# A change to a kernel

A Trainium2 kernel in raw Bass. Each change is traced through the code before it is run; then its result is given, and at the end why.

## The inputs

From the reference program:

~~~python
kernel_name = 'mk_gnn_resnorm_d1_gnn_r32_1f46d2'
_drawn_inputs = setup_inputs
def setup_inputs(seed: int=0):
    np.random.seed(seed)
    _w = jnp.asarray
    def _rec_inputs():
        import jax
        import jax.numpy as jnp
        _gk = jax.random.key(seed)
        x = -0.0003713 + 1 * jax.random.normal(jax.random.fold_in(_gk, 1), (50000, 128), jnp.float32)
        _s = jax.random.randint(jax.random.fold_in(_gk, 2), (25000,), 0, 50000, jnp.int32)
        _d = jax.random.randint(jax.random.fold_in(_gk, 3), (25000,), 0, 50000, jnp.int32)
        _loop = jnp.arange(50000, dtype=jnp.int32)
        src = jnp.concatenate([_s, _d, _loop])
        dst = jnp.concatenate([_d, _s, _loop])
        _o = jnp.argsort(dst, stable=True)
        src = src[_o]
        dst = dst[_o]
        return (x, src, dst)
    x, src, dst = _rec_inputs()
    def _L0_gnn_setup():
        import jax, jax.numpy as jnp
        import numpy as np
        NUM_NODES = 3125
        NUM_EDGES = 50000
        IN_DIM = 128
        OUT_DIM = 128
        key = jax.random.key(seed)
        k_x, k_e, k_ws, k_bs, k_wn, k_bn = jax.random.split(key, 6)
        bound = 1.0 / np.sqrt(IN_DIM)
        return {'x': jax.random.normal(k_x, (NUM_NODES, IN_DIM), dtype=jnp.float32), 'W_self': jax.random.uniform(k_ws, (OUT_DIM, IN_DIM), jnp.float32, -bound, bound), 'b_self': jax.random.uniform(k_bs, (OUT_DIM,), jnp.float32, -bound, bound), 'W_neigh': jax.random.uniform(k_wn, (OUT_DIM, IN_DIM), jnp.float32, -bound, bound), 'b_neigh': jax.random.uniform(k_bn, (OUT_DIM,), jnp.float32, -bound, bound), 'edge_index': jax.random.randint(k_e, (2, NUM_EDGES), 0, NUM_NODES, dtype=jnp.int64)}
    _L0_gnn_all = _L0_gnn_setup()
    _L0_gnn_in = {k: v for k, v in _L0_gnn_all.items() if k in ('W_self', 'b_self', 'W_neigh', 'b_neigh')}
    del _L0_gnn_all
    return {'x': x, 'src': src, 'dst': dst, 'L0_gnn_W_self': _L0_gnn_in['W_self'], 'L0_gnn_b_self': _L0_gnn_in['b_self'], 'L0_gnn_W_neigh': _L0_gnn_in['W_neigh'], 'L0_gnn_b_neigh': _L0_gnn_in['b_neigh']}
def setup_inputs(seed=0):
    import zlib
    import numpy as np
    out = dict(_drawn_inputs(seed))
    spreads = {}
    factors = {}
    for name, (base, spread) in spreads.items():
        noise = np.random.default_rng([zlib.crc32(name.encode()), seed]).standard_normal(out[name].shape)
        drawn = base * np.exp(spread * noise) if base else spread * noise
        out[name] = jnp.asarray(drawn.astype(out[name].dtype))
    for name, factor in factors.items():
        out[name] = (out[name] * factor).astype(out[name].dtype)
    return out
~~~

## The kernel

This version passes the check below. Parts that the changes do not touch are left out, as marked.

~~~python
import numpy as np
import concourse.bass as bass
from concourse import mybir
from contextlib import ExitStack
FP32 = mybir.dt.float32
BF16 = mybir.dt.bfloat16
INT32 = mybir.dt.int32
ALU = mybir.AluOpType
ACT = mybir.ActivationFunctionType
AXIS_X = mybir.AxisListType.X
P = 128
NODES, DIM, EDGES = 50000, 128, 100000
EPS = 1e-5
EDGE_ROWS = 125
EDGE_COLS = EDGES // EDGE_ROWS
BLOCK = 200
BLOCKS = EDGES // BLOCK
BLOCKS_PER_ROW = EDGE_COLS // BLOCK
TILES = -(-NODES // P)
LAST_ROWS = NODES - (TILES - 1) * P
PACKED = EDGES - NODES
CHUNKS = -(-PACKED // P)
COLUMNS = 4
SPREAD = 99
ENTRIES = SPREAD * COLUMNS
WINDOW = 312
SHIFT_BITS = 8
HIGH_BITS = -(1 << 16)
PAD = 400
NO_NODE = 65535
AT_ONCE = 2
TRIO = 3
TRIOS = -(-TILES // TRIO)
FIRST_TRIOS = SPREAD // TRIO
DEEP = 4
PARTS = 3
BIAS_ROWS = (TRIO + 1) * PARTS
SPAN = 192
PAIR = 2
LONGEST = WINDOW - P
LAP = 4096
MARGIN = SPAN
LAPS = -(-NODES // LAP)
DRIFT = 640
TIGHT_DRIFT = 384
END_DRIFT = 192
TIGHT_CHUNKS = 42
END_CHUNKS = 9
RING = 96
GATHER_SEMS = 8
SUM_BANKS = 4
LOAD = 8
GEN_EDGES = 125
GEN_STEPS = EDGES // GEN_EDGES
GEN_ROWS = 125
GEN_TILES = NODES // GEN_ROWS
ZERO_ROWS = 28
SUM_ROWS = 14 * P * ZERO_ROWS
def gnn_kernel(nc, x, src, dst, w_self, b_self, w_neigh, b_neigh, out):
    with ExitStack() as ctx:
        def sb(name, shape, dtype=FP32):
            return ctx.enter_context(nc.sbuf_tensor(name, shape, dtype))
        def sem(name):
            return ctx.enter_context(nc.semaphore(name))
        weights = build_constants(nc, sb, sem, w_self, b_self, w_neigh, b_neigh)
        with ExitStack() as fast:
            build_common_case(nc, fast, weights, x, src, dst, out)
        with ExitStack() as general:
            build_general_case(nc, general, weights, x, src, dst, out)
def drift_of(chunk):
    from_end = min(chunk, CHUNKS - chunk)
    return END_DRIFT if from_end <= END_CHUNKS else TIGHT_DRIFT if from_end <= TIGHT_CHUNKS else DRIFT
def chunks_starting_below(node):
    return 1 + max(c for c in range(CHUNKS) if P * c - drift_of(c) < node)
def whole_pairs(chunks):
    return min(CHUNKS, -(-chunks // PAIR) * PAIR)
def sums_needed(trio):
    return chunks_starting_below(P * TRIO * (trio + 1))
def sums_ahead(trio):
    return whole_pairs(sums_needed(min(trio, TRIOS - 1)) + PAIR)
def lap_joined_after(lap):
    return chunks_starting_below(lap * LAP)
def lap_read_by(lap):
    return min(TRIOS - 1, (lap * LAP + MARGIN - 1) // (P * TRIO))
def lap_reused_from(lap):
    return -(-((lap + 1) * LAP - DRIFT - SPAN + 1) // P)
class Constants:
    pass
def build_constants(nc, sb, sem, w_self, b_self, w_neigh, b_neigh):
# ... lines 90 to 106 left out
    k.bias_part = sb("bias_part", [1, 3, 2, DIM], BF16)
    k.bias = sb("bias", [BIAS_ROWS, TRIO, DIM], BF16)
    k.row0 = sb("row0", [P, P])
    k.is_row0 = sb("is_row0", [P, 1])
# ... lines 111 to 114 left out
def return_sems(k, sem):
    k.iotas = sem("iotas")
    k.weights_landed = sem("weights_landed")
    k.bn_landed = sem("bn_landed")
    k.consts_made = sem("consts_made")
    k.weights_turned = sem("weights_turned")
    k.weights_copied = sem("weights_copied")
    k.parts_made = sem("parts_made")
    k.parts_landed = sem("parts_landed")
def build_common_case(nc, ctx, k, x, src, dst, out):
    def sb(name, shape, dtype=FP32):
        return ctx.enter_context(nc.sbuf_tensor(name, shape, dtype))
    def sem(name):
        return ctx.enter_context(nc.semaphore(name))
    def scratch(name, shape, dtype):
        return nc.dram_tensor(name, shape, dtype, kind="Internal").ap()
# ... lines 131 to 158 left out
    dst_window = sb("dst_window", [SPREAD, COLUMNS, WINDOW + 1], INT32)
    tile_dst = sb("tile_dst", [SPREAD, COLUMNS, WINDOW + 1], INT32)
    words = [sb(f"words{i}", [SPREAD, AT_ONCE, WINDOW], INT32) for i in range(2)]
    flag = sb("flag", [SPREAD, AT_ONCE, WINDOW])
    moves = sb("moves", [SPREAD, AT_ONCE, WINDOW], INT32)
    first_dst = sb("first_dst", [SPREAD, COLUMNS])
    pair_field = sb("pair_field", [SPREAD, 2, COLUMNS, P], INT32)
    pair_value = sb("pair_value", [SPREAD, 2, COLUMNS, P])
    chunk_src = sb("chunk_src", [P, ENTRIES], INT32)
    chunk_dst = sb("chunk_dst", [P, ENTRIES])
    first_node = sb("first_node", [P, ENTRIES])
    local = sb("local", [P, ENTRIES])
    carry = sb("carry", [P, ENTRIES])
    offset_all = sb("offset_all", [1, ENTRIES], INT32)
    offsets = sb("offsets", [1, ENTRIES + LOAD], INT32)
    raw_at = sb("raw_at", [SPREAD, WINDOW])
    kept_in_tile = sb("kept_in_tile", [SPREAD, COLUMNS])
    degrees = sb("degrees", [SPREAD, COLUMNS, P], BF16)
    expected = sb("expected", [1, CHUNKS])
    gap = sb("gap", [1, CHUNKS])
    faults = sb("faults", [1, 8])
    unused = sb("unused", [1, CHUNKS])
    columns = sb("columns", [P, SPAN + 2])
    ring = sb("ring", [P, RING, DIM])
    x_in = [sb(f"x_in{i}", [P, TRIO, DIM]) for i in range(DEEP)]
    pick = [sb(f"pick{i}", [P, TRIO, SPAN + 2]) for i in range(DEEP)]
    sums_t = sb("sums_t", [P, LAP + MARGIN])
    x_t = [sb(f"x_t{i}", [P, TRIO, P]) for i in range(2)]
    degrees_t = [sb(f"degrees_t{i}", [BIAS_ROWS, P], BF16) for i in range(DEEP)]
    y = [sb(f"y{i}", [P, TRIO, DIM]) for i in range(DEEP)]
    stats = [sb(f"stats{i}", [P, TRIO, 6]) for i in range(DEEP)]
    mean_var = [sb(f"mean_var{i}", [P, TRIO, 2]) for i in range(DEEP)]
    std = [sb(f"std{i}", [P, TRIO]) for i in range(DEEP)]
    rstd = [sb(f"rstd{i}", [P, TRIO]) for i in range(DEEP)]
    minus_mean = [sb(f"minus_mean{i}", [P, TRIO]) for i in range(DEEP)]
    result = [sb(f"result{i}", [P, TRIO, DIM]) for i in range(DEEP)]
    bank = [ctx.enter_context(nc.psum_tensor(f"bank{i}", [P, 512], FP32)) for i in range(8)]
    sum_bank, xt_bank, h_bank, list_bank = bank[0:4], bank[4], bank[5:7], bank[7]
    ends_bank = bank[0:2]
    edges_landed = sem("edges_landed")
    next_landed = sem("next_landed")
    next_set = sem("next_set")
    pads_set = sem("pads_set")
    padded_stored = sem("padded_stored")
    ends_landed = sem("ends_landed")
    ends_known = sem("ends_known")
    ends_spread = sem("ends_spread")
    blocks_found = sem("blocks_found")
    block_landed = [sem(f"block_landed{i}") for i in range(2 * COLUMNS)]
    places_found = sem("places_found")
    window_landed = [sem(f"window_landed{i}") for i in range(COLUMNS)]
    tile_window_landed = [sem(f"tile_window_landed{i}") for i in range(COLUMNS)]
    fields_done = sem("fields_done")
    fields_turned = sem("fields_turned")
    chunks_known = sem("chunks_known")
    firsts_spread = sem("firsts_spread")
    offsets_known = sem("offsets_known")
    locals_known = sem("locals_known")
    degrees_done = sem("degrees_done")
    degrees_stored = sem("degrees_stored")
    dve_order = sem("dve_order")
    checks_done = sem("checks_done")
    checks_summed = sem("checks_summed")
    gathered = [sem(f"gathered{i}") for i in range(GATHER_SEMS)]
    sums_cleared = sem("sums_cleared")
    x_landed = [sem(f"x_landed{i}") for i in range(DEEP)]
    degrees_landed = [sem(f"degrees_landed{i}") for i in range(DEEP)]
    pick_built = sem("pick_built")
    chunks_summed = sem("chunks_summed")
    sums_placed = sem("sums_placed")
    laps_joined = sem("laps_joined")
    laps_cleared = sem("laps_cleared")
    xt_turned = sem("xt_turned")
    xt_copied = sem("xt_copied")
    h_done = sem("h_done")
    y_done = sem("y_done")
    stats_done = sem("stats_done")
    mean_var_done = sem("mean_var_done")
    std_done = sem("std_done")
    rstd_done = sem("rstd_done")
    norm_ready = sem("norm_ready")
    result_done = sem("result_done")
    stored = [sem(f"stored{i}") for i in range(DEEP)]
    def tiles_of(tau):
        return (1, LAST_ROWS) if tau == TRIOS - 1 else (TRIO, P)
    def chunks_of(tau):
        return range(tau * TRIO, min(tau * TRIO + TRIO, CHUNKS))
    def rows_of(dram, tau):
        tiles, rows = tiles_of(tau)
        first = tau * TRIO * P
        return dram[first:first + (tiles - 1) * P + rows, :].rearrange("(t p) d -> p t d", t=tiles)
    def gathers_upto(tau):
        return 16 * (TRIO * (tau // GATHER_SEMS) + len(chunks_of(tau)))
    joined_at = {(lap * LAP) // (P * TRIO): lap for lap in range(1, LAPS)}
    cleared_at = {lap_read_by(lap): lap for lap in range(LAPS - 1)}
    with nc.Block() as block_:
        @block_.sync
        def _(sp):
            sp.dma_start(end_dst[:], dst.rearrange("(b e) -> b e", e=BLOCK)[:, BLOCK - 1:BLOCK].rearrange("b o -> o b"),
                         allow_slow_non_contiguous=True).then_inc(ends_landed, 16)
            for padded, edges in ((dst_padded, dst), (src_padded, src)):
                sp.dma_start(padded[0:EDGES, :].rearrange("(p e) o -> p (e o)", p=EDGE_ROWS),
                             edges.rearrange("(p e) -> p e", p=EDGE_ROWS)).then_inc(padded_stored, 16)
            sp.wait_ge(pads_set, 2)
            for a, padded in enumerate((src_padded, dst_padded)):
                sp.dma_start(padded[EDGES:EDGES + PAD, :].rearrange("e o -> o e"), pads[:, a, :]).then_inc(padded_stored, 16)
            sp.dma_start(k.ws[:], w_self).then_inc(k.weights_landed, 16)
            sp.dma_start(k.wn[:], w_neigh).then_inc(k.weights_landed, 16)
            sp.dma_start(k.bs_row[:], b_self.rearrange("(a d) -> a d", a=1)).then_inc(k.weights_landed, 16)
            sp.dma_start(k.bn_row[:], b_neigh.rearrange("(a d) -> a d", a=1)).then_inc(k.weights_landed, 16)
            sp.dma_start(k.bn[:], b_neigh.rearrange("(a d) -> a d", a=1).partition_broadcast(P)).then_inc(k.bn_landed, 16)
            def load_x(tau):
                if tau >= DEEP:
                    sp.wait_ge(y_done, tau - DEEP + 1)
                sp.dma_start(x_in[tau % DEEP][0:tiles_of(tau)[1], 0:tiles_of(tau)[0], :], rows_of(x, tau)).then_inc(x_landed[tau % DEEP], 16)
            def load_degrees(tau):
                tiles, _ = tiles_of(tau)
                if tau >= DEEP:
                    sp.wait_ge(h_done, tau - DEEP + 1)
                sp.dma_start(degrees_t[tau % DEEP][0:tiles * PARTS, :],
                             degrees_dram[tau * TRIO * PARTS:(tau * TRIO + tiles) * PARTS, :]).then_inc(degrees_landed[tau % DEEP], 16)
            def store_degrees(part, j0, j1):
                sp.wait_ge(degrees_done, part)
                for j in range(j0, j1):
                    sp.dma_start(degrees_dram[j * SPREAD * PARTS:(j + 1) * SPREAD * PARTS, :].rearrange("(p a) n -> p a n", a=PARTS),
                                 degrees[:, j, :].unsqueeze(1).to_broadcast([SPREAD, PARTS, P])).then_inc(degrees_stored, 16)
                sp.wait_ge(degrees_stored, 16 * j1)
            def store(tau):
                tiles, rows = tiles_of(tau)
                sp.wait_ge(result_done, tau + 1)
                sp.dma_start(rows_of(out, tau), result[tau % DEEP][0:rows, 0:tiles, :]).then_inc(stored[tau % DEEP], 16)
            for tau in range(DEEP):
                load_x(tau)
            sp.dma_start(edge_src[:], src.rearrange("(p e) -> p e", p=EDGE_ROWS)).then_inc(edges_landed, 16)
            sp.dma_start(edge_dst[:, 0:EDGE_COLS], dst.rearrange("(p e) -> p e", p=EDGE_ROWS)).then_inc(edges_landed, 16)
            sp.wait_ge(next_set, 1)
            sp.dma_start(edge_dst[0:EDGE_ROWS - 1, EDGE_COLS:EDGE_COLS + 1],
                         dst.rearrange("(p e) -> p e", p=EDGE_ROWS)[1:EDGE_ROWS, 0:1],
                         allow_slow_non_contiguous=True).then_inc(next_landed, 16)
            sp.wait_ge(k.parts_made, 3)
            for q in range(TRIO):
                sp.dma_start(k.bias[q * PARTS:(q + 1) * PARTS, q, :], k.bias_part[:, :, 0, :]).then_inc(k.parts_landed, 16)
                sp.dma_start(k.bias[TRIO * PARTS:BIAS_ROWS, q, :], k.bias_part[:, :, 1, :]).then_inc(k.parts_landed, 16)
            store_degrees(1, 0, 1)
            for tau in range(DEEP):
# ... lines 304 to 317 left out
        def _(pool):
            def iota(out_, pattern, multiplier, base=0):
                return nc.gpsimd.iota(out_, pattern, base=base, channel_multiplier=multiplier, allow_small_or_imprecise_dtypes=True)
            iota(end_at[:], [[BLOCK, BLOCKS]], 0, BLOCK - 1).then_inc(k.iotas, 1)
            iota(limit[:], [[P * SPREAD, COLUMNS]], P).then_inc(k.iotas, 1)
            iota(k.column[:], [[1, P]], 0).then_inc(k.iotas, 1)
            iota(k.partition[:], [[1, 1]], 1).then_inc(k.iotas, 1)
            iota(raw_at[:], [[1, WINDOW]], 0).then_inc(k.iotas, 1)
            iota(columns[:], [[1, SPAN + 2]], 0).then_inc(k.iotas, 1)
            iota(expected[:], [[P, CHUNKS]], 0).then_inc(k.iotas, 1)
            nc.gpsimd.memset(sums_t[:, 0:MARGIN], 0.0).then_inc(sums_cleared, 1)
            nc.gpsimd.memset(sums_t[:, LAP:LAP + MARGIN], 0.0).then_inc(sums_cleared, 1)
            def load_blocks(a, js):
                for j in js:
                    nc.gpsimd.indirect_dma_start(dst_block[:, a, j, :], None, dst.rearrange("(b e) -> b e", e=BLOCK),
                                                 bass.IndirectOffsetOnAxis(ap=block_index[:, a, j:j + 1], axis=0)
                                                 ).then_inc(block_landed[a * COLUMNS + j], 16)
            def load_windows(js):
                for j in js:
                    for mine, padded in ((dst_window, dst_padded), (src_window, src_padded)):
                        nc.gpsimd.indirect_dma_start(mine[:, j, :], None, padded,
                                                     bass.IndirectOffsetOnAxis(ap=place_index[:, 0, j:j + 1], axis=0)
                                                     ).then_inc(window_landed[j], 16)
            def load_tile_windows(js):
                for j in js:
                    nc.gpsimd.indirect_dma_start(tile_dst[:, j, :], None, dst_padded,
                                                 bass.IndirectOffsetOnAxis(ap=place_index[:, 1, j:j + 1], axis=0)
                                                 ).then_inc(tile_window_landed[j], 16)
            pool.wait_ge(blocks_found, 1)
# ... lines 347 to 358 left out
            def gather(c):
                tau = c // TRIO
                if c % TRIO == 0 and tau >= GATHER_SEMS:
                    pool.wait_ge(gathered[tau % GATHER_SEMS], gathers_upto(tau - GATHER_SEMS))
                if c >= RING:
                    pool.wait_ge(chunks_summed, c - RING + 1)
                nc.gpsimd.indirect_dma_start(ring[:, c % RING, :], None, x,
                                             bass.IndirectOffsetOnAxis(ap=chunk_src[:, c:c + 1], axis=0)
                                             ).then_inc(gathered[tau % GATHER_SEMS], 16)
            pool.wait_ge(chunks_known, 1)
# ... lines 369 to 377 left out
        def _(dve):
            chain = [0]
            def link(ins):
                chain[0] += 1
                ins.then_inc(dve_order, 1)
                dve.wait_ge(dve_order, chain[0])
# ... lines 384 to 398 left out
            for i in range(DEEP):
                v.memset(degrees_t[i][:], 1.0)
            link(v.memset(k.bias[:], 0.0))
            def find_blocks(a, j0, j1):
                for j in range(j0, j1):
                    ins = v.tensor_scalar(below[j][:], ends_bank[a][0:SPREAD, 0:BLOCKS],
                                          limit[:, j:j + 1], 0.0, (ALU.is_le, ALU.is_lt)[a], ALU.add, accum_out=counts[:, a, j:j + 1])
                link(ins)
                link(v.tensor_scalar(block[:, a, j0:j1], counts[:, a, j0:j1], float(BLOCKS - 1), None, ALU.min))
                v.tensor_copy(block_index[:, a, j0:j1], block[:, a, j0:j1]).then_inc(blocks_found, 1)
            def find_rank_places(j0, j1):
                for j in range(j0, j1):
                    dve.wait_ge(block_landed[j], 16)
                v.tensor_tensor(dst_ahead[:, j0:j1, :], dst_block[:, 0, j0:j1, :],
                                raw_at[:, 0:BLOCK].unsqueeze(1).to_broadcast([SPREAD, j1 - j0, BLOCK]), ALU.subtract)
                link(v.scalar_tensor_tensor(rank_bound[:, j0:j1], block[:, 0, j0:j1], float(BLOCK), limit[:, j0:j1], ALU.mult, ALU.subtract))
                for j in range(j0, j1):
                    ins = v.tensor_scalar(below[j][:, 0:BLOCK], dst_ahead[:, j, :], rank_bound[:, j:j + 1], 0.0,
                                          ALU.is_ge, ALU.add, accum_out=in_block[:, 0, j:j + 1])
                link(ins)
                link(v.scalar_tensor_tensor(place[:, 0, j0:j1], block[:, 0, j0:j1], float(BLOCK), in_block[:, 0, j0:j1], ALU.mult, ALU.add))
                v.tensor_scalar(place_index[:, 0, j0:j1], place[:, 0, j0:j1], -1.0, None, ALU.add).then_inc(places_found, 1)
            def find_tile_places(j0, j1):
                for j in range(j0, j1):
                    dve.wait_ge(block_landed[COLUMNS + j], 16)
                    ins = v.tensor_scalar(below[j][:, 0:BLOCK], dst_block[:, 1, j, :], limit[:, j:j + 1], 0.0,
                                          ALU.is_lt, ALU.add, accum_out=in_block[:, 1, j:j + 1])
                link(ins)
                link(v.scalar_tensor_tensor(place[:, 1, j0:j1], block[:, 1, j0:j1], float(BLOCK), in_block[:, 1, j0:j1], ALU.mult, ALU.add))
                v.tensor_copy(place_index[:, 1, j0:j1], place[:, 1, j0:j1]).then_inc(places_found, 1)
# ... lines 429 to 435 left out
            def pack_start(j0, j1):
                js, at = slice(j0, j1), slice(0, j1 - j0)
                for j in range(j0, j1):
                    dve.wait_ge(window_landed[j], 32)
                v.tensor_tensor(flag[:, at, :], dst_window[:, js, 1:WINDOW + 1], dst_window[:, js, 0:WINDOW], ALU.is_equal)
                link(v.tensor_copy(first_dst[:, js], dst_window[:, js, 0]))
                for j in range(j0, j1):
                    ins = v.scalar_tensor_tensor(moves[:, j - j0, :], dst_window[:, j, 0:WINDOW], first_dst[:, j:j + 1], flag[:, j - j0, :],
                                                 ALU.subtract, ALU.mult)
                link(ins)
                link(v.scalar_tensor_tensor(words[1][:, at, :], src_window[:, js, :], 16, moves[:, at, :],
                                            ALU.logical_shift_left, ALU.bitwise_or))
            def shift_select(j0, j1, bit):
                js = slice(0, j1 - j0)
                step = 1 << bit
                old, new = 1 - bit % 2, bit % 2
                put = min(WINDOW, P + (1 << SHIFT_BITS) - 2 * step)
                read = min(WINDOW, put + step)
                link(v.tensor_scalar(moves[:, js, 0:read], words[old][:, js, 0:read], 31 - bit, 31,
                                     ALU.logical_shift_left, ALU.arith_shift_right))
                link(v.scalar_tensor_tensor(words[new][:, js, 0:put], moves[:, js, 0:put], -1, words[old][:, js, 0:put],
                                            ALU.bitwise_xor, ALU.bitwise_and))
            def shift_move(j0, j1, bit):
                js = slice(0, j1 - j0)
                step = 1 << bit
                old, new = 1 - bit % 2, bit % 2
                put = min(WINDOW, P + (1 << SHIFT_BITS) - 2 * step)
                read = min(WINDOW, put + step)
                link(v.copy_predicated(words[new][:, js, 0:read - step], moves[:, js, step:read], words[old][:, js, step:read]))
            def pack_bits(j0, j1, bits):
                for bit in bits:
                    shift_select(j0, j1, bit)
                    shift_move(j0, j1, bit)
            def pack_end(j0, j1):
                js, at = slice(j0, j1), slice(0, j1 - j0)
                final = words[1 - SHIFT_BITS % 2]
                v.tensor_scalar(pair_field[:, 0, js, :], final[:, at, 0:P], 16, None, ALU.logical_shift_right)
                link(v.tensor_scalar(pair_field[:, 1, js, :], final[:, at, 0:P], 0xFFFF, None, ALU.bitwise_and))
                for j in range(j0, j1):
                    v.tensor_scalar(pair_value[:, 1, j, :], pair_field[:, 1, j, :], first_dst[:, j:j + 1], None, ALU.add)
                v.tensor_copy(pair_value[:, 0, js, :], pair_field[:, 0, js, :]).then_inc(fields_done, 1)
            def degrees_start(j0, j1):
                js, at = slice(j0, j1), slice(0, j1 - j0)
                for j in range(j0, j1):
                    dve.wait_ge(tile_window_landed[j], 16)
                v.tensor_tensor(flag[:, at, :], tile_dst[:, js, 1:WINDOW + 1], tile_dst[:, js, 0:WINDOW], ALU.not_equal)
                for j in range(j0, j1):
                    ins = v.scalar_tensor_tensor(moves[:, j - j0, :], tile_dst[:, j, 0:WINDOW], limit[:, j:j + 1], raw_at[:], ALU.subtract, ALU.subtract)
                link(ins)
                link(v.scalar_tensor_tensor(words[1][:, at, :], moves[:, at, :], -1.0, flag[:, at, :], ALU.mult, ALU.mult))
            def degrees_bits(j0, j1, bits):
                pack_bits(j0, j1, bits)
            def degrees_end(j0, j1):
                js = slice(j0, j1)
                at = slice(0, j1 - j0)
                final = words[1 - SHIFT_BITS % 2]
                v.reduce_max(kept_in_tile[:, js], final[:, at, 0:P], AXIS_X)
                v.tensor_copy(degrees[:, js, 0:1], final[:, at, 0:1])
                link(v.tensor_tensor(degrees[:, js, 1:P], final[:, at, 1:P], final[:, at, 0:P - 1], ALU.subtract))
                dve.sem_inc(degrees_done, 1)
            def spread_lists(part, c0, c1):
                r0, r1 = max(c0 - 1, 0), c1 - 1
                dve.wait_ge(firsts_spread, part)
                link(v.tensor_copy(first_node[:, c0:c1], list_bank[:, 0:c1 - c0]))
                v.tensor_copy(offset_all[:, c0:c1], first_node[0:1, c0:c1])
                v.tensor_tensor(carry[:, r0:r1], chunk_dst[:, r0:r1], first_node[:, r0 + 1:r1 + 1], ALU.is_equal)
                link(v.tensor_tensor(local[:, c0:c1], chunk_dst[:, c0:c1], first_node[:, c0:c1], ALU.subtract))
                link(v.scalar_tensor_tensor(local[:, r0:r1], carry[:, r0:r1], float(SPAN), local[:, r0:r1], ALU.mult, ALU.max))
                v.tensor_scalar(offsets[:, c0:c1], offset_all[:, c0:c1], LAP - 1, None, ALU.bitwise_and).then_inc(offsets_known, 1)
            dve.wait_ge(k.weights_landed, 64)
# ... lines 506 to 516 left out
            def take_lists(part, j0, j1):
                c0, c1 = j0 * SPREAD, j1 * SPREAD
                dve.wait_ge(fields_turned, part)
                v.tensor_scalar(chunk_src[:, c0:c1], list_bank[:, 0:c1 - c0], float(NODES - 1), None, ALU.min).then_inc(chunks_known, 1)
                v.tensor_copy(chunk_dst[:, c0:c1], list_bank[:, c1 - c0:2 * (c1 - c0)]).then_inc(chunks_known, 1)
                dve.wait_ge(chunks_known, 2 * part)
# ... lines 523 to 530 left out
            def check_edges():
                dve.wait_ge(edges_landed, 32)
                dve.wait_ge(next_landed, 16)
                v.tensor_tensor(flag_a[:], edge_src[:], edge_dst[:, 0:EDGE_COLS], ALU.is_equal)
                link(v.tensor_tensor(flag_b[:], edge_dst[:, 1:EDGE_COLS + 1], edge_dst[:, 0:EDGE_COLS], ALU.not_equal))
                link(v.tensor_tensor(flag_b[:], flag_a[:], flag_b[:], ALU.mult))
                v.reduce_sum(checks[0:EDGE_ROWS, 2:3], flag_b[:], AXIS_X)
                link(v.tensor_tensor(flag_a[:], edge_dst[:, 1:EDGE_COLS + 1], edge_dst[:, 0:EDGE_COLS], ALU.is_lt))
                link(v.reduce_sum(checks[0:EDGE_ROWS, 0:1], flag_a[:], AXIS_X))
            def check():
                def count(column, values, bound, how):
                    link(v.tensor_scalar(unused[:, 0:values.shape[1]], values, float(bound), 0.0, how, ALU.add, accum_out=faults[:, column:column + 1]))
# ... lines 543 to 556 left out
            def conclude():
                dve.wait_ge(checks_summed, 1)
                link(v.tensor_copy(check_sums[:], list_bank[0:1, 0:4]))
                link(v.tensor_scalar(check_sums[:, 2:4], check_sums[:, 2:4], float(PACKED), None, ALU.not_equal))
                link(v.reduce_sum(check_all[:], check_sums[:], AXIS_X))
                link(v.tensor_scalar(k.needs_general[:], check_all[:], 0.0, None, ALU.is_gt))
            def build_picks(tau):
                if tau >= DEEP:
                    dve.wait_ge(chunks_summed, TRIO * (tau - DEEP + 1))
                for c in chunks_of(tau):
                    ins = v.tensor_scalar(pick[tau % DEEP][:, c % TRIO, :], columns[:], local[:, c:c + 1], None, ALU.is_equal)
                ins.then_inc(pick_built, 1)
            def residual(tau):
                b = tau % 2
                tiles, rows = tiles_of(tau)
                dve.wait_ge(h_done, tau + 1)
                if tau >= DEEP:
                    dve.wait_ge(result_done, tau - (DEEP - 1))
                v.scalar_tensor_tensor(y[tau % DEEP][0:rows, 0:tiles, :],
                                       h_bank[b][0:rows, 0:tiles * DIM].rearrange("p (q d) -> p q d", q=tiles), 0.0,
                                       x_in[tau % DEEP][0:rows, 0:tiles, :], ALU.max, ALU.add).then_inc(y_done, 1)
            def join_laps(lap):
                dve.wait_ge(sums_placed, lap_joined_after(lap))
                link(v.tensor_tensor(sums_t[:, 0:MARGIN], sums_t[:, 0:MARGIN], sums_t[:, LAP:LAP + MARGIN], ALU.add))
                v.memset(sums_t[:, LAP:LAP + MARGIN], 0.0).then_inc(laps_joined, 1)
            def clear_lap(lap):
                dve.wait_ge(h_done, lap_read_by(lap) + 1)
                v.memset(sums_t[:, 0:MARGIN], 0.0).then_inc(laps_cleared, 1)
            def statistics(tau):
                b = tau % DEEP
                tiles, rows = tiles_of(tau)
                dve.wait_ge(y_done, tau + 1)
                for q in range(tiles):
                    ins = v.bn_stats(stats[b][0:rows, q, :], y[b][0:rows, q, :])
                ins.then_inc(stats_done, 1)
            def aggregate(tau):
                b = tau % DEEP
                tiles, rows = tiles_of(tau)
                dve.wait_ge(stats_done, tau + 1)
                for q in range(tiles):
                    ins = v.bn_aggr(mean_var[b][0:rows, q, :], stats[b][0:rows, q, :])
                ins.then_inc(mean_var_done, 1)
            def invert(tau):
                b = tau % DEEP
                tiles, rows = tiles_of(tau)
                dve.wait_ge(std_done, tau + 1)
                v.reciprocal(rstd[b][0:rows, 0:tiles], std[b][0:rows, 0:tiles]).then_inc(rstd_done, 1)
            def scale_mean(tau):
                b = tau % DEEP
                tiles, rows = tiles_of(tau)
                dve.wait_ge(rstd_done, tau + 1)
                v.scalar_tensor_tensor(minus_mean[b][0:rows, 0:tiles], mean_var[b][0:rows, 0:tiles, 0], -1.0,
                                       rstd[b][0:rows, 0:tiles], ALU.mult, ALU.mult).then_inc(norm_ready, 1)
            def later_lists(t):
# ... lines 611 to 626 left out
                if t == 20:
                    pack_start(2, COLUMNS)
                if 21 <= t < 37 and t % 2:
                    shift_select(2, COLUMNS, (t - 21) // 2)
                if 21 <= t < 37 and t % 2 == 0:
                    shift_move(2, COLUMNS, (t - 21) // 2)
                if t == 37:
                    pack_end(2, COLUMNS)
                if t == 38:
                    degrees_start(2, COLUMNS)
                if t == 39:
                    take_lists(3, 2, COLUMNS)
                if 39 <= t < 55 and t % 2:
                    shift_select(2, COLUMNS, (t - 39) // 2)
                if 39 <= t < 55 and t % 2 == 0:
                    shift_move(2, COLUMNS, (t - 39) // 2)
                if t == 41:
                    spread_lists(3, 2 * SPREAD, ENTRIES)
                if t == 55:
                    degrees_end(2, COLUMNS)
                if t == 60:
                    check_edges()
                if t == 65:
                    check()
            build_picks(0)
            degrees_start(0, 1)
            degrees_bits(0, 1, range(0, 3))
            build_picks(1)
            degrees_bits(0, 1, range(3, 6))
            build_picks(2)
            degrees_bits(0, 1, range(6, SHIFT_BITS))
            degrees_end(0, 1)
            built = 3
            for t in range(TRIOS + 2):
                if 1 <= t <= TRIOS:
                    residual(t - 1)
                if t + 1 in joined_at:
                    join_laps(joined_at[t + 1])
                if t - 1 in cleared_at:
                    clear_lap(cleared_at[t - 1])
                while built * TRIO < sums_ahead(t + 1):
                    build_picks(built)
                    built += 1
                if 1 <= t <= TRIOS:
                    statistics(t - 1)
                if 2 <= t < TRIOS + 2:
                    invert(t - 2)
                if 1 <= t <= TRIOS:
                    aggregate(t - 1)
                if 2 <= t < TRIOS + 2:
                    scale_mean(t - 2)
                later_lists(t)
            conclude()
        @block_.tensor
        def _(pe):
            mm = nc.tensor.matmul
            for a in range(2):
                pe.wait_ge(ends_known, a + 1)
                mm(ends_bank[a][0:SPREAD, 0:BLOCKS], ones_row[0:1, 0:SPREAD], ends[:, a, :], start=True, stop=True).then_inc(ends_spread, 1)
            pe.wait_ge(k.consts_made, 2)
            for i, w in enumerate((k.ws, k.wn, k.wsum)):
                nc.tensor.transpose(bank[3 + i][:, 0:P], w[:], k.identity[:]).then_inc(k.weights_turned, 1)
            def turn_x(tau):
                tiles, rows = tiles_of(tau)
                pe.wait_ge(x_landed[tau % DEEP], 16 * (tau // DEEP + 1))
                if tau >= 1:
                    pe.wait_ge(xt_copied, tau)
                for q in range(tiles):
                    ins = nc.tensor.transpose(xt_bank[:, q * P:q * P + rows], x_in[tau % DEEP][0:rows, q, :], k.identity[0:rows, 0:rows])
                ins.then_inc(xt_turned, 1)
            def sum_chunk(c):
                tau = c // TRIO
                if c % TRIO == 0:
                    pe.wait_ge(pick_built, tau + 1)
                    pe.wait_ge(gathered[tau % GATHER_SEMS], gathers_upto(tau))
                frame = SPAN * (c % PAIR)
                into = sum_bank[c // PAIR % SUM_BANKS]
                carried = 1 - c % PAIR
                ins = mm(into[:, frame:frame + SPAN + carried], ring[:, c % RING, :], pick[tau % DEEP][:, c % TRIO, 0:SPAN + carried],
                         start=(c == 0), stop=True, skip_group_check=True)
                if c % PAIR == 1:
                    if c // PAIR + 1 >= SUM_BANKS:
                        pe.wait_ge(sums_placed, PAIR * (c // PAIR + 2 - SUM_BANKS))
                    ins = mm(sum_bank[(c // PAIR + 1) % SUM_BANKS][:, 0:1], ring[:, c % RING, :], carry[:, c:c + 1], start=True, stop=False, skip_group_check=True)
                ins.then_inc(chunks_summed, 1)
            def products(tau):
                b = tau % 2
                tiles, rows = tiles_of(tau)
                pe.wait_ge(degrees_landed[tau % DEEP], 16 * (tau // DEEP + 1))
                pe.wait_ge(xt_copied, tau + 1)
                if tau >= 2:
                    pe.wait_ge(y_done, tau - 1)
                pe.wait_ge(sums_placed, sums_needed(tau))
                if tau in joined_at:
                    pe.wait_ge(laps_joined, joined_at[tau])
                mm(h_bank[b][0:rows, 0:tiles * DIM], degrees_t[tau % DEEP][:, 0:rows], k.bias[:, 0:tiles, :], start=True, stop=False)
                for q in range(tiles):
                    h = h_bank[b][0:rows, q * DIM:q * DIM + DIM]
                    at = (tau * TRIO + q) * P % LAP
                    mm(h, x_t[b][:, q, 0:rows], k.wsum_t[:], start=False, stop=False)
                    ins = mm(h, sums_t[:, at:at + rows], k.wn_t[:], start=False, stop=(q == tiles - 1))
                ins.then_inc(h_done, 1)
            def turn_lists(part, j0, j1):
                pe.wait_ge(fields_done, part)
                for a in range(2):
                    for j in range(j0, j1):
                        at = (a * (j1 - j0) + j - j0) * SPREAD
                        ins = nc.tensor.transpose(list_bank[:, at:at + SPREAD], pair_value[:, a, j, :], k.identity[0:SPREAD, 0:SPREAD])
                ins.then_inc(fields_turned, 1)
            def spread_firsts(part, j0, j1):
                pe.wait_ge(chunks_known, 2 * part)
                mm(list_bank[:, 0:(j1 - j0) * SPREAD], k.row0[:], chunk_dst[:, j0 * SPREAD:j1 * SPREAD],
                   start=True, stop=True).then_inc(firsts_spread, 1)
            def later_lists(t):
                if t == 11:
                    turn_lists(2, 1, 2)
                if t == 13:
                    spread_firsts(2, 1, 2)
                if t == 39:
                    turn_lists(3, 2, COLUMNS)
                if t == 41:
                    spread_firsts(3, 2, COLUMNS)
            turn_lists(1, 0, 1)
            spread_firsts(1, 0, 1)
            pe.wait_ge(k.weights_copied, 3)
            pe.wait_ge(k.parts_landed, 16 * 2 * TRIO)
            turn_x(0)
            summed = 0
            for t in range(TRIOS):
                later_lists(t)
                while summed < sums_ahead(t):
                    sum_chunk(summed)
                    summed += 1
                if t + 1 < TRIOS:
                    turn_x(t + 1)
                products(t)
            pe.wait_ge(checks_done, 1)
            mm(list_bank[0:1, 0:4], k.ones[:, 0:1], checks[:], start=True, stop=True).then_inc(checks_summed, 1)
        @block_.scalar
        def _(act):
            for i, w_t in enumerate((k.ws_t, k.wn_t, k.wsum_t)):
                act.wait_ge(k.weights_turned, i + 1)
                nc.scalar.copy(w_t[:], bank[3 + i][:, 0:P]).then_inc(k.weights_copied, 1)
            held = []
            def load_offsets(c):
                while held:
                    act.free_register(held.pop())
                act.wait_ge(offsets_known, 1 + (c + LOAD > SPREAD) + (c + LOAD > 2 * SPREAD))
                held.extend(act.alloc_register(nc.get_next_instruction_name().replace("I-", "offset")) for _ in range(LOAD))
                act.load(held[:], offsets[:, c:c + LOAD])
            def place_sums(c):
                if c % LOAD == 0:
                    load_offsets(c)
                at = act.snap(held[c % LOAD], min_val=0, max_val=LAP - 1)
                if c % PAIR == 0:
                    act.wait_ge(chunks_summed, min(c + PAIR, CHUNKS))
                if c == 0:
                    act.wait_ge(sums_cleared, 2)
                else:
                    act.wait_ge(sums_placed, c)
                for lap in range(1, LAPS):
                    if c == lap_joined_after(lap):
                        act.wait_ge(laps_joined, lap)
                    if c == lap_reused_from(lap - 1):
                        act.wait_ge(laps_cleared, lap)
                free_of = (P * c + DRIFT + SPAN - 1 - LAP) // (P * TRIO)
                if free_of >= 0:
                    act.wait_ge(h_done, free_of + 1)
                frame = SPAN * (c % PAIR)
                nc.scalar.copy(sums_t[:, bass.ds(at, SPAN)], sum_bank[c // PAIR % SUM_BANKS][:, frame:frame + SPAN]).then_inc(sums_placed, 1)
            def copy_x_t(tau):
                b = tau % 2
                tiles, rows = tiles_of(tau)
                act.wait_ge(xt_turned, tau + 1)
                if tau >= 2:
                    act.wait_ge(h_done, tau - 1)
                nc.scalar.copy(x_t[b][:, 0:tiles, 0:rows],
                               xt_bank[:, 0:tiles * P].rearrange("p (q w) -> p q w", q=tiles)[:, :, 0:rows]
                               ).then_inc(xt_copied, 1)
            def deviation(tau):
                b = tau % DEEP
                tiles, rows = tiles_of(tau)
                act.wait_ge(mean_var_done, tau + 1)
                nc.scalar.activation(std[b][0:rows, 0:tiles], mean_var[b][0:rows, 0:tiles, 1], ACT.Sqrt,
                                     bias=k.eps[0:rows, 0:1], scale=1.0).then_inc(std_done, 1)
            def normalise(tau):
                b = tau % DEEP
                tiles, rows = tiles_of(tau)
                act.wait_ge(norm_ready, tau + 1)
                if tau >= DEEP:
                    act.wait_ge(stored[b], 16 * (tau // DEEP))
                for q in range(tiles):
                    ins = nc.scalar.activation(result[b][0:rows, q, :], y[b][0:rows, q, :], ACT.Identity,
                                               bias=minus_mean[b][0:rows, q:q + 1], scale=rstd[b][0:rows, q:q + 1])
                ins.then_inc(result_done, 1)
            copy_x_t(0)
            placed = 0
            for t in range(TRIOS + 3):
                while placed < sums_ahead(t):
                    place_sums(placed)
                    placed += 1
                if t + 1 < TRIOS:
                    copy_x_t(t + 1)
                if 2 <= t < TRIOS + 2:
                    deviation(t - 2)
                if t >= 3:
                    normalise(t - 3)
def build_general_case(nc, ctx, k, x, src, dst, out):
    ROW = DIM + 4
    def sb(name, shape, dtype=FP32):
        return ctx.enter_context(nc.sbuf_tensor(name, shape, dtype))
    def sem(name):
        return ctx.enter_context(nc.semaphore(name))
    sums_dram = nc.dram_tensor("sums_dram", (SUM_ROWS, ROW), FP32, kind="Internal").ap()
    zero_rows = sb("zero_rows", [P, ZERO_ROWS * ROW])
    bs = sb("bs", [P, DIM])
    dst_line = sb("dst_line", [GEN_EDGES, GEN_EDGES], INT32)
    dst_own = sb("dst_own", [GEN_EDGES, 1], INT32)
    src_own = sb("src_own", [GEN_EDGES, 1], INT32)
    dst_value = sb("dst_value", [GEN_EDGES, 1])
    spare_row = sb("spare_row", [GEN_EDGES, 1])
    earlier = sb("earlier", [GEN_EDGES, GEN_EDGES])
    same = sb("same", [GEN_EDGES, GEN_EDGES])
    same_earlier = sb("same_earlier", [GEN_EDGES, GEN_EDGES])
    repeats = sb("repeats", [GEN_EDGES, 1])
    is_repeat = sb("is_repeat", [GEN_EDGES, 1])
    to_spare = sb("to_spare", [GEN_EDGES, 1])
    moved = sb("moved", [GEN_EDGES, 1])
    target = sb("target", [GEN_EDGES, 1], INT32)
    rows = sb("rows", [GEN_EDGES, ROW])
    totals = sb("totals", [GEN_EDGES, ROW])
    x_rows = sb("x_rows", [GEN_ROWS, DIM])
    sum_rows = sb("sum_rows", [GEN_ROWS, ROW])
    x_turned = sb("x_turned", [P, 2, GEN_ROWS])
    biased = sb("biased", [GEN_ROWS, DIM])
    before_relu = sb("before_relu", [GEN_ROWS, DIM])
    y = sb("gen_y", [GEN_ROWS, DIM])
    stats = sb("gen_stats", [GEN_ROWS, 6])
    mean_var = sb("gen_mean_var", [GEN_ROWS, 2])
    std = sb("gen_std", [GEN_ROWS, 1])
    rstd = sb("gen_rstd", [GEN_ROWS, 1])
    result = sb("gen_result", [GEN_ROWS, DIM])
    totals_bank = ctx.enter_context(nc.psum_tensor("totals_bank", [P, 512], FP32))
    turn_bank = ctx.enter_context(nc.psum_tensor("turn_bank", [P, 512], FP32))
    h_bank = ctx.enter_context(nc.psum_tensor("gen_h_bank", [P, 512], FP32))
# ... lines 872 to 893 left out
    EDGE_LINKS = 9
    TILE_LINKS = 5
    def only_if_needed(engine, program):
        needed = engine.value_load(k.needs_general[0:1, 0:1], min_val=0, max_val=1)
        with engine.If(needed > 0):
            program(engine)
            engine.nop()
        with engine.Else():
            engine.nop()
        engine.nop()
    with nc.Block() as block:
        @block.sync
        def _(sp):
            def program(sp):
# ... lines 908 to 912 left out
                with sp.Fori(0, GEN_STEPS, 1) as s:
                    edges = bass.ds(s * GEN_EDGES, GEN_EDGES)
                    sp.dma_start(dst_line[:], dst[edges].rearrange("(a e) -> a e", a=1).partition_broadcast(GEN_EDGES)).then_inc(step_landed, 16)
                    sp.dma_start(dst_own[:], dst[edges].rearrange("(e a) -> e a", a=1)).then_inc(step_landed, 16)
# ... lines 917 to 919 left out
                with sp.Fori(0, GEN_TILES, 1) as n:
                    nodes = bass.ds(n * GEN_ROWS, GEN_ROWS)
                    sp.dma_start(x_rows[:], x[nodes, :]).then_inc(tile_landed, 16)
                    sp.dma_start(sum_rows[:], sums_dram[nodes, :]).then_inc(tile_landed, 16)
# ... lines 924 to 927 left out
        def _(pool):
            def program(pool):
                pool.wait_ge(zeroed, 16 * (SUM_ROWS // (P * ZERO_ROWS)))
                with pool.Fori(0, GEN_STEPS, 1) as s:
                    pool.wait_ge(step_landed, s * 48 + 48)
                    pool.sem_inc(rows_wanted, 1)
                    nc.gpsimd.indirect_dma_start(rows[:, 0:DIM], None, x,
                                                 bass.IndirectOffsetOnAxis(ap=src_own[:, 0:1], axis=0)).then_inc(rows_landed, 16)
                    pool.wait_ge(target_done, s + 1)
                    pool.wait_ge(totals_copied, s + 1)
                    pool.sem_inc(adds_wanted, 1)
                    nc.gpsimd.indirect_dma_start(sums_dram, bass.IndirectOffsetOnAxis(ap=target[:, 0:1], axis=0), totals[:], None,
                                                 compute_op=ALU.add).then_inc(added, 16)
            only_if_needed(pool, program)
# ... lines 942 to 953 left out
                    def link(ins):
                        links[0] += 1
                        ins.then_inc(order, 1)
                        dve.wait_ge(order, s * EDGE_LINKS + links[0])
# ... lines 958 to 976 left out
                    def link(ins):
                        links[0] += 1
                        ins.then_inc(order, 1)
                        dve.wait_ge(order, n * TILE_LINKS + (GEN_STEPS * EDGE_LINKS + links[0]))
# ... lines 981 to 992 left out
        @block.tensor
        def _(pe):
            def program(pe):
                mm = nc.tensor.matmul
                pe.wait_ge(zeros_set, 2)
                with pe.Fori(0, GEN_STEPS, 1) as s:
                    pe.wait_ge(same_done, s + 1)
                    pe.wait_ge(rows_landed, s * 16 + 16)
                    mm(totals_bank[0:GEN_EDGES, 0:ROW], same[:], rows[:], start=True, stop=True).then_inc(totals_done, 1)
                with pe.Fori(0, GEN_TILES, 1) as n:
                    pe.wait_ge(tile_landed, n * 32 + 32)
                    nc.tensor.transpose(turn_bank[:, 0:GEN_ROWS], x_rows[:], k.identity[0:GEN_ROWS, 0:GEN_ROWS])
                    nc.tensor.transpose(turn_bank[:, GEN_ROWS:2 * GEN_ROWS], sum_rows[:, 0:DIM],
                                        k.identity[0:GEN_ROWS, 0:GEN_ROWS]).then_inc(turned, 1)
                    pe.wait_ge(turned_copied, n + 1)
                    mm(h_bank[0:GEN_ROWS, 0:DIM], x_turned[:, 0, :], k.ws_t[:], start=True, stop=False)
                    mm(h_bank[0:GEN_ROWS, 0:DIM], x_turned[:, 1, :], k.wn_t[:], start=False, stop=True).then_inc(h_done, 1)
            only_if_needed(pe, program)
        @block.scalar
        def _(act):
            def program(act):
                with act.Fori(0, GEN_TILES, 1) as n:
                    act.wait_ge(turned, n + 1)
                    nc.scalar.copy(x_turned[:], turn_bank[:, 0:2 * GEN_ROWS].rearrange("p (a r) -> p a r", a=2)).then_inc(turned_copied, 1)
                    act.wait_ge(var_done, n + 1)
                    nc.scalar.activation(std[:], mean_var[:, 1:2], ACT.Sqrt, bias=k.eps[0:GEN_ROWS, 0:1], scale=1.0).then_inc(std_done, 1)
                    act.wait_ge(result_done, n + 1)
                    act.dma_start(out[bass.ds(n * GEN_ROWS, GEN_ROWS), :], result[:]).then_inc(stored, 16)
                act.wait_ge(stored, GEN_TILES * 16)
            only_if_needed(act, program)
INPUTS = ["x", "src", "dst", "L0_gnn_W_self", "L0_gnn_b_self", "L0_gnn_W_neigh", "L0_gnn_b_neigh"]
def kernel(**inputs):
    import concourse.bacc as bacc
    from concourse.bass_utils import run_bass_kernel_spmd
    nc = bacc.Bacc("TRN2", target_bir_lowering=False, num_devices=1)
    arrays, args = {}, []
    for name in INPUTS:
        a = np.ascontiguousarray(inputs[name])
        arrays[f"in_{name}"] = a
        args.append(nc.dram_tensor(f"in_{name}", a.shape, mybir.dt.from_np(a.dtype), kind="ExternalInput").ap())
    out = nc.dram_tensor("out", (NODES, DIM), FP32, kind="ExternalOutput").ap()
# ... lines 1034 to 1037 left out
~~~

## The check

Each version is built for the chip and then run in the instruction-level simulator with its race detector on. The run must end, and the outputs must be finite and agree with the reference within bounds. A version can fail by a data race, a semaphore race, a deadlock, NaN or inf, wrong values, a read of memory that it has not written, or a refusal by the build. The simulator fills memory that was never written with NaN and refuses most reads of bytes that still belong to an earlier tile.

## Change 1, to the kernel above

~~~diff
--- before.py
+++ after.py
@@ -226,6 +226,7 @@
     pick_built = sem("pick_built")
     chunks_summed = sem("chunks_summed")
     sums_placed = sem("sums_placed")
+    carries_placed = sem("carries_placed")
     laps_joined = sem("laps_joined")
     laps_cleared = sem("laps_cleared")
     xt_turned = sem("xt_turned")
@@ -701,13 +702,10 @@
                     pe.wait_ge(gathered[tau % GATHER_SEMS], gathers_upto(tau))
                 frame = SPAN * (c % PAIR)
                 into = sum_bank[c // PAIR % SUM_BANKS]
-                carried = 1 - c % PAIR
-                ins = mm(into[:, frame:frame + SPAN + carried], ring[:, c % RING, :], pick[tau % DEEP][:, c % TRIO, 0:SPAN + carried],
-                         start=(c == 0), stop=True, skip_group_check=True)
-                if c % PAIR == 1:
-                    if c // PAIR + 1 >= SUM_BANKS:
-                        pe.wait_ge(sums_placed, PAIR * (c // PAIR + 2 - SUM_BANKS))
-                    ins = mm(sum_bank[(c // PAIR + 1) % SUM_BANKS][:, 0:1], ring[:, c % RING, :], carry[:, c:c + 1], start=True, stop=False, skip_group_check=True)
+                if c % PAIR == 0 and c // PAIR >= SUM_BANKS - 1:
+                    pe.wait_ge(sums_placed, PAIR * (c // PAIR + 2 - SUM_BANKS))
+                ins = mm(into[:, frame:frame + SPAN + 1], ring[:, c % RING, :], pick[tau % DEEP][:, c % TRIO, 0:SPAN + 1],
+                         start=(c % PAIR == 0), stop=True, skip_group_check=True)
                 ins.then_inc(chunks_summed, 1)
             def products(tau):
                 b = tau % 2
@@ -793,7 +791,14 @@
                 if free_of >= 0:
                     act.wait_ge(h_done, free_of + 1)
                 frame = SPAN * (c % PAIR)
-                nc.scalar.copy(sums_t[:, bass.ds(at, SPAN)], sum_bank[c // PAIR % SUM_BANKS][:, frame:frame + SPAN]).then_inc(sums_placed, 1)
+                whole = sum_bank[c // PAIR % SUM_BANKS]
+                if c > 1 and c % PAIR == 1:
+                    act.wait_ge(carries_placed, c // PAIR)
+                nc.scalar.copy(sums_t[:, bass.ds(at, SPAN)], whole[:, frame:frame + SPAN]).then_inc(sums_placed, 1)
+                if c > 0 and c % PAIR == 0:
+                    act.wait_ge(sums_placed, c + 1)
+                    nc.scalar.activation(sums_t[:, bass.ds(at, 1)], sum_bank[(c // PAIR - 1) % SUM_BANKS][:, PAIR * SPAN:PAIR * SPAN + 1],
+                                         ACT.Identity, bias=sums_t[:, bass.ds(at, 1)], scale=1.0).then_inc(carries_placed, 1)
             def copy_x_t(tau):
                 b = tau % 2
                 tiles, rows = tiles_of(tau)
~~~

### Trace

1. The diff, hunk by hunk.
- Semaphores: `carries_placed` is new.
- `sum_chunk`: the one-column carry matmul into the next bank goes. Every chunk now writes `SPAN + 1` = 193 columns at `frame`. `start` becomes `c % PAIR == 0`. The `sums_placed` wait moves from odd chunks to even ones.
- `place_sums`: odd chunks wait on `carries_placed`. After the copy of an even chunk, a new activation adds column 384 of the previous pair's bank onto `sums_t[:, ds(at, 1)]`.

2. Does each pair's bank still sum correctly? Chunk 0 has `start=True`, clears the bank's bits and overwrites columns 0..192. Chunk 1 has `start=False` at frame 192 and writes 192..384. It adds at 192, where the bit is set, and overwrites 193..384, where it is clear. The Trainium skill's PSUM page states this: `first_mm` clears bits for the whole bank, and other matmuls add only where the bit is set. The last column is 384 of 512. So column 192 is chunk 0's carry plus chunk 1's first node, and column 384 is chunk 1's carry.

3. Is `pick` column 192 the carry for odd chunks as well? `spread_lists` puts `local` at 192 where `carry` is 1, for every chunk in `r0:r1`. `columns` runs 0..193 and `pick` is 194 wide, so column 192 is written and equals the old `carry` vector. The even chunks already relied on it.

4. Where is the carry added? The carry of chunk c-1 belongs to the first node of chunk c, and `at` is that node modulo 4096. Chunk c-1 holds zero there, because its entries moved to 192. For c=2 the copy writes `at..at+191`, then the activation adds bank 0's column 384 at `at`, reading pair `c // PAIR - 1` = 0. The value is right.

5. Local order on ScalarE. At c=2 the activation follows `act.wait_ge(sums_placed, 3)`, so the copied word has landed before it is the bias. Chunk 3 waits `carries_placed >= 1`. Chunk 389 waits 194, and even chunks 2..388 give 194 increments. Chunk 390 gives the 195th, with no odd chunk after it. The counts agree.

6. Bank reuse. Pair p waits `sums_placed >= 2(p-2)`. Pair 4 waits for 4 and overwrites bank 0. Its column 384 is read by chunk 2's activation, and chunk 3's copy, the fourth increment, waited for that. Pair 3 waits for 2, and its bank is new to the chunk sums. For c=390 (pair 195) the wait is 386, which covers the carry of chunk 384 reading pair 191. No collision.

7. Can the earlier wait lock? An even c needs c-4 chunks placed, and placing chunk c-5 needs at most c-4 summed. The lap waits: chunk 386 waits `laps_joined` 12, and that join needs 386 placed, which c=390 also asks for. An earlier trio's `sums_ahead` reaches at most about the chunk of the join itself, so c-4 stays below it. No cycle.

8. Who else trusted `sums_placed` to mean the sum is whole? `products(tau)` waits `sums_needed(tau)`. When that is odd, the last chunk is even and its addition may be outstanding. For tau=0, 128c-192 < 384 gives c up to 4 and a count of 5. Chunk 4 begins near node 512, while the trio reads 0..383. With drift 384 the chunk starts near node+256, with drift 640 near node+512; random deviations are about 70 and 112. The bytes should differ.

9. The last trios: `sums_needed(129)` and `sums_needed(130)` are both 391, and chunk 390 begins near node 49920, which they read. Is its addition ordered? ScalarE reaches 391 placements at t=128 (`sums_needed(128)` = 389, plus 2), then issues `copy_x_t(129)`. `products(129)` waits `xt_copied >= 130`. The Trainium skill says ScalarE's queue is strict FIFO; that alone does not speak of completion. The kernel already credits a batch to its last increment, as `normalise` does over three activations. On that model the addition is before the read.

10. `join_laps(lap)` waits only `sums_placed >= lap_joined_after(lap)`, then writes `sums_t[:, 0:192]` and 4096..4287. For lap 1: 128c-384 < 4096 gives c=34, a count of 35. Chunk 34 is even, so its addition comes after the 35th increment with nothing ordering it against VectorE. VectorE has by then seen `h_done` 9, which reaches back only to ScalarE's t=7 and 30 chunks. Do the bytes meet? Chunk 34 begins near node 4352, offset 256, with a spread near 63 nodes. It touches 0..191 only if it begins below 4288, about one standard deviation low.

11. The other laps. With drift 640 the last chunk is 32·lap+4, even, near offset 512, about three deviations from 192. Lap 11 uses drift 384: c=354, offset near 256, spread near 65. Lap 12 has count 386, whose last chunk is odd, and the addition of 384 is already done. So laps 1 and 11 are exposed, each with roughly one chance in six, depending on the drawn edges. These cannot be computed from the text. Register-addressed copies already ran unordered beside `products`, so the comparison must go by actual addresses for the original to pass.

12. `clear_lap`: chunks from `lap_reused_from` wait `laps_cleared` before their copy, and the addition follows the copy. No new reach.

13. Legality of the activation: a PSUM input of one fp32 column, an SBUF output, and a `[P, 1]` SBUF bias. A per-partition pointer bias is allowed by the Trainium skill's ScalarE page. This bias has a register-held offset, unlike every other bias printed; the skill does not say whether that pointer field takes one. The output offset form is already used by the copy. In place, one word per partition is read and written by one instruction.

14. Weighing. The arithmetic, bank reuse and counts hold. The riskiest access is the addition for chunk 34 (and 354) beside `join_laps`, closed only by its likely offset near 256, beyond the 192 columns joined. A data race there is the leading failure if the draw runs low; the register-addressed bias is the next. The forecast is a pass, with real doubt.

Verdict before the run: it passes the check (chance of passing: 60 in 100).

### Result

The version failed with a data race.

~~~text
RaceCondition: Single-core race (core 0)
READ(sums_t) without proper synchronization with prior op WRITE(sums_t) which is DVE instruction #1712, but this READ is only synchronized with DVE instructions through #1702.
Prior Instruction I-5330 : DVE TensorTensor wait:S[sums_placed]>=355 out=[dt.float32@sums_t_set:[[4288, 128], [1, 192]]] in=[dt.float32@sums_t_set:[[4288, 128], [1, 192]], dt.float32@sums_t_set+4096:[[4288, 128], [1, 192]]] op=AluOpType.add  update:S[dve_order]++1
Current Instruction I-14100 : ACT Activation wait:S[sums_placed]>=355 out=[dt.float32@sums_t_set:R[Activation_tmp_14097][[4288, 128], [1, 1]]] in=[dt.float32@bank0_set+384:[[512, 128], [1, 1]], dt.float32@sums_t_set:R[Activation_tmp_14097][[4288, 128], [1, 1]], 1, 0] func=ActivationFunctionType.Identity  update:S[carries_placed]++1
~~~

## Trying a fix

Steps 10 and 11 found it. I-5330 is `join_laps(11)`, waiting `sums_placed` 355; I-14100 is chunk 354's addition, which waits for that same 355th increment instead of preceding it. A repair must make `sums_placed` count even chunks after their addition, which also orders step 9's `products` reads.

~~~diff
--- before.py
+++ after.py
@@ -793,11 +793,10 @@
                 frame = SPAN * (c % PAIR)
                 whole = sum_bank[c // PAIR % SUM_BANKS]
-                if c > 1 and c % PAIR == 1:
+                carries = c > 0 and c % PAIR == 0
+                nc.scalar.copy(sums_t[:, bass.ds(at, SPAN)], whole[:, frame:frame + SPAN]).then_inc(carries_placed if carries else sums_placed, 1)
+                if carries:
                     act.wait_ge(carries_placed, c // PAIR)
-                nc.scalar.copy(sums_t[:, bass.ds(at, SPAN)], whole[:, frame:frame + SPAN]).then_inc(sums_placed, 1)
-                if c > 0 and c % PAIR == 0:
-                    act.wait_ge(sums_placed, c + 1)
                     nc.scalar.activation(sums_t[:, bass.ds(at, 1)], sum_bank[(c // PAIR - 1) % SUM_BANKS][:, PAIR * SPAN:PAIR * SPAN + 1],
-                                         ACT.Identity, bias=sums_t[:, bass.ds(at, 1)], scale=1.0).then_inc(carries_placed, 1)
+                                         ACT.Identity, bias=sums_t[:, bass.ds(at, 1)], scale=1.0).then_inc(sums_placed, 1)
             def copy_x_t(tau):
                 b = tau % 2
~~~

Each chunk still gives one `sums_placed` increment, 391 in all, now after its addition where it has one. `carries_placed` counts 195 even copies, and `c // PAIR` asks for exactly the copy just issued. Odd chunks are held by `sums_placed >= c`, and pair p's bank wait covers the addition. The addition needs nothing beyond its own copy, so no cycle appears. A wrong value that the race hid is the remaining risk; a pass is likely. Chance of passing: 88 in 100.

The patched version passed the check.

The run confirms that the race of `join_laps(11)` is gone and that values and counts hold; the patched version was not run on a chip. It is a cure: the increment now follows the addition, and the change stays whole. It gives up the overlap of that addition with waiters on `sums_placed`. "A repair must make `sums_placed` count" is too strong: `join_laps` waiting for `carries_placed` 177 would order this pair too.

## Why change 1 failed

The rule comes from the code: reaching a count of `sums_placed` has to mean that those chunks are finished in `sums_t`, because `join_laps` and `products` read it so and neither waits for `carries_placed`. Before the change the carry was added in PSUM ahead of the copy, so one increment covered everything. On a chip the overlap could lose the carry or the joined margin in that word; the Trainium skill's overview calls unsynchronised engine access to the same memory a real hazard.

The trace in hindsight. Step 10 found the exact missing order: the addition comes after the increment "with nothing ordering it against VectorE", and step 11 named laps 1 and 11 as exposed. The error is in step 14, which let a probability serve as the closing line: "closed only by its likely offset near 256". Two exposures of about one in six already give about three in ten. Step 11 left out laps 2 to 10 by the same likelihood: their last counted chunk, 32·lap+4, is even too, and a drift of 640 lets it begin in the joined columns. Step 8 set aside reads of `products` by the same kind of likelihood, which the patched version replaces with an order.

The code showed that distance was no protection. Chunk 354 is expected at node 45312, and `drift_of` lets it begin up to 384 nodes lower, which is below the lap's boundary at 45056. `lap_joined_after` counts it for that reason. Where the chunk begins at nodes 45056 to 45247, inside that bound, the added word lies in the 192 columns that `join_laps(11)` writes.

Step 9 rests on a model of completion; in the patched version `sums_placed` covers chunk 390's addition directly, so that argument is not needed. The register-held bias doubted in step 13 is still there, and the build and the simulator accepted it. The counts of steps 5 and 11 hold.

To carry over. When a change appends a second write to work already announced by a semaphore, recheck every waiter on that count: the increment belongs on the last write, or each waiter whose bytes that write can meet needs another order against it. A likely distance between data-dependent addresses does not stand in for an order when the kernel's own drift bound lets them meet.
